# A change to a kernel

A Trainium2 kernel in Tile for eight cores. Each change is traced through the code before it is run; then its result is given, and at the end why.

## The inputs

From the reference program:

~~~python
kernel_name = 'mk_rec_standalone_d1_rec_r8_ec5f32'
_drawn_inputs = setup_float32
def setup_float32(seed: int=0):
    np.random.seed(seed)
    _w = jnp.asarray
    def _rec_inputs():
        import jax
        import jax.numpy as jnp
        _rk = jax.random.key(0)
        r_x0 = jax.random.bernoulli(jax.random.fold_in(_rk, 1), 1e-05, (1024, 12500)).astype(jnp.float32)
        r_x1 = jax.random.bernoulli(jax.random.fold_in(_rk, 2), 2e-05, (1024, 6250)).astype(jnp.float32)
        r_x2 = jax.random.bernoulli(jax.random.fold_in(_rk, 3), 5e-05, (1024, 2500)).astype(jnp.float32)
        r_x3 = jax.random.bernoulli(jax.random.fold_in(_rk, 4), 0.0001, (1024, 1250)).astype(jnp.float32)
        r_x4 = jax.random.bernoulli(jax.random.fold_in(_rk, 5), 0.0002, (1024, 625)).astype(jnp.float32)
        r_x5 = jax.random.bernoulli(jax.random.fold_in(_rk, 6), 0.0005, (1024, 250)).astype(jnp.float32)
        r_x6 = jax.random.bernoulli(jax.random.fold_in(_rk, 7), 0.001, (1024, 1000)).astype(jnp.float32)
        r_x7 = jax.random.bernoulli(jax.random.fold_in(_rk, 8), 0.002, (1024, 500)).astype(jnp.float32)
        r_x8 = jax.random.bernoulli(jax.random.fold_in(_rk, 9), 0.005, (1024, 200)).astype(jnp.float32)
        r_x9 = jax.random.bernoulli(jax.random.fold_in(_rk, 10), 0.01, (1024, 100)).astype(jnp.float32)
        return (r_x0, r_x1, r_x2, r_x3, r_x4, r_x5, r_x6, r_x7, r_x8, r_x9)
    r_x0, r_x1, r_x2, r_x3, r_x4, r_x5, r_x6, r_x7, r_x8, r_x9 = _rec_inputs()
    def _L0_rec_setup():
        import jax, jax.numpy as jnp
        import numpy as np
        VOCABS = [12500, 6250, 2500, 1250, 625, 250, 1000, 500, 200, 100]
        BATCH = 1024
        EMB_DIM = 64
        key = jax.random.key(0)
        inp = {}
        for i, v in enumerate(VOCABS):
            key, k_idx, k_w = jax.random.split(key, 3)
            idx = jax.random.randint(k_idx, (BATCH,), 0, v)
            inp[f'x{i}'] = jax.nn.one_hot(idx, v, dtype=jnp.float32)
            inp[f'w{i}'] = jax.random.normal(k_w, (v, EMB_DIM), dtype=jnp.float32) * 0.05
        return inp
    _L0_rec_all = _L0_rec_setup()
    _L0_rec_in = {k: v for k, v in _L0_rec_all.items() if k in ('w0', 'w1', 'w2', 'w3', 'w4', 'w5', 'w6', 'w7', 'w8', 'w9')}
    del _L0_rec_all
    return {'r_x0': r_x0, 'r_x1': r_x1, 'r_x2': r_x2, 'r_x3': r_x3, 'r_x4': r_x4, 'r_x5': r_x5, 'r_x6': r_x6, 'r_x7': r_x7, 'r_x8': r_x8, 'r_x9': r_x9, 'L0_rec_w0': _L0_rec_in['w0'], 'L0_rec_w1': _L0_rec_in['w1'], 'L0_rec_w2': _L0_rec_in['w2'], 'L0_rec_w3': _L0_rec_in['w3'], 'L0_rec_w4': _L0_rec_in['w4'], 'L0_rec_w5': _L0_rec_in['w5'], 'L0_rec_w6': _L0_rec_in['w6'], 'L0_rec_w7': _L0_rec_in['w7'], 'L0_rec_w8': _L0_rec_in['w8'], 'L0_rec_w9': _L0_rec_in['w9']}
def setup_float32(seed=0):
    import zlib
    import numpy as np
    out = dict(_drawn_inputs(seed))
    spreads = {}
    factors = {}
    for name, (base, spread) in spreads.items():
        noise = np.random.default_rng([zlib.crc32(name.encode()), seed]).standard_normal(out[name].shape)
        drawn = base * np.exp(spread * noise) if base else spread * noise
        out[name] = jnp.asarray(drawn.astype(out[name].dtype))
    for name, factor in factors.items():
        out[name] = (out[name] * factor).astype(out[name].dtype)
    return out
def setup_inputs():
    return {k: jnp.asarray(v).astype(jnp.bfloat16) for k, v in setup_float32(0).items()}
~~~

## The kernel

This version passes the check below.

~~~python
import math
import numpy as np
from concourse import bass, mybir
from concourse.libnrt import PhysicalAddress, get_dma_mask_from_physical, logical_to_physical_core_id
BF = mybir.dt.bfloat16
F32 = mybir.dt.float32
U32 = mybir.dt.uint32
ET = mybir.EngineType
ACTF = mybir.ActivationFunctionType
ALU = mybir.AluOpType
V = [12500, 6250, 2500, 1250, 625, 250, 1000, 500, 200, 100]
NH = 8
XW = 896
NXT = 4
NPS = 3
ROLE = [0, 6, 7, 1, 2, 3, 4, 5]
STAGED = (6, 7)
FIRST = {6: (0, 1, 4, 5), 7: (0, 4, 5)}
THEN = {6: (7, 6, 2, 3), 7: (1, 7, 2, 6, 3)}
END = 1000
def input_shard_spec():
    return {}
class Part:
    def __init__(self, table, off, g0, starts, width, lo=0, hi=None):
        self.t, self.off, self.g0, self.starts, self.width = table, off, g0, starts, width
        self.lo, self.hi = lo, hi
def plan(role):
    if role == 0:
        segs = [(0, 5), (320, 5), (640, 1)]
        parts = [(0, 0, 0, [9940 + 640 * g for g in range(4)], 640), (9, 640, 0, [0, 25, 50, 75], 25)]
    elif role <= 5:
        segs = [(512, 5), (0, 4), (256, 4)]
        base, wd, t = {1: (0, 828, 0), 2: (3312, 828, 0), 3: (6624, 829, 0), 4: (0, 782, 1), 5: (3122, 782, 1)}[role]
        parts = [(t, 0, 0, [base + wd * g for g in range(4)], wd)]
    elif role == 6:
        segs = [(0, 5), (320, 5), (640, 4)]
        parts = [
            (2, 0, 0, [0, 625, 1250, 1875], 625),
            (7, 640, 0, [0, 248], 256),
            (8, 640, 2, [0], 256),
        ]
    else:
        segs = [(0, 5), (320, 5), (640, 4)]
        parts = [
            (3, 0, 0, [0, 310, 620, 930], 320),
            (4, 320, 0, [0, 310], 320),
            (5, 320, 2, [0], 256),
            (6, 640, 0, [0, 248, 496, 744], 256),
        ]
    return segs, parts
SLOTS = {
    0: [(9, [(2, 0, 128)]), (0, [(0, 0, 128), (1, 0, 128)])],
    6: [(2, [(0, 0, 128), (1, 0, 128)]), (7, [(2, 0, 64)]), (8, [(2, 64, 32)])],
    7: [(3, [(0, 0, 128)]), (4, [(1, 0, 64)]), (5, [(1, 64, 32)]), (6, [(2, 0, 128)])],
}
SENDS = {6: [(0, 1, 192), (1, 2, 512)], 7: [(0, 4, 256)]}
def x_loads(role, h):
    segs, parts = plan(role)
    out = []
    for t, off, g0, starts, wd in parts:
        stride = starts[1] - starts[0] if len(starts) > 1 else 0
        groups = [(g0, starts, wd)]
        if h == NH - 1 and starts[-1] + wd > V[t]:
            groups = [(g0, starts[:-1], wd)] if len(starts) > 1 else []
            groups.append((g0 + len(starts) - 1, starts[-1:], V[t] - starts[-1]))
        for gg, ss, ww in groups:
            mine = [i for i, (c, n) in enumerate(segs) if c < off + ww and off < c + 64 * n]
            cuts = [[i] for i in mine]
            if role == 6 and 0 < h < 3:
                cuts = [mine]
            for cut in cuts:
                a = max(off, segs[cut[0]][0])
                c, n = segs[cut[-1]]
                b = min(off + ww, c + 64 * n)
                out.append((cut, t, a, gg, len(ss), stride, ss[0] + a - off, b - a))
    return out
def x_pads(role, h):
    segs, _ = plan(role)
    width = max(c + 64 * n for c, n in segs)
    holes = []
    for g in range(4):
        cov = sorted((a, a + wd) for _, _, a, gg, ng, _, _, wd in x_loads(role, h) if gg <= g < gg + ng)
        at = 0
        for a, b in cov + [(width, width)]:
            if a > at:
                holes.append([g, 1, at, a])
            at = max(at, b)
    if {(a, b) for _, _, a, b in holes} and all((0, 1) and sum(1 for q in holes if q[2:] == p[2:]) == 4 for p in holes):
        return [[0, 4, a, b] for a, b in sorted({(a, b) for _, _, a, b in holes})]
    return holes
def w_plan(role):
    segs, parts = plan(role)
    loads, zeroed, masks = [], set(), {}
    for t, off, g0, starts, wd in parts:
        for si, (c, n) in enumerate(segs):
            if not (c < off + wd and off < c + 64 * n):
                continue
            run, lo = 2 * n, c - off
            d = starts[1] - starts[0] if len(starts) > 1 else 0
            full = [g for g, s in enumerate(starts) if s + lo + 32 * run <= V[t]]
            if len(starts) < 4 or len(full) < len(starts):
                zeroed.add(si)
            if full:
                loads.append((si, 32 * g0, 32 * len(full), t, starts[0] + lo, d, len(full), run))
            for g in range(len(full), len(starts)):
                first = starts[g] + lo
                rows = V[t] - first
                p = 32 * (g0 + g)
                if rows >= run:
                    loads.append((si, p, rows // run, t, first, 0, 1, run))
                if rows % run:
                    loads.append((si, p + rows // run, 1, t, first + rows // run * run, 0, 1, rows % run))
            for g in range(1, len(starts)):
                dup = max(0, min(starts[g - 1] + wd, V[t]) - starts[g] - lo)
                assert dup % run == 0
                if dup:
                    masks.setdefault(si, []).append((32 * (g0 + g), dup // run))
    return loads, zeroed, masks
def phys_of(logical, node):
    return PhysicalAddress.from_phys(logical_to_physical_core_id(logical, node, trn_type="TRN2"), node_id=node)
class Track:
    def __init__(self, engines, sems):
        self.e, self.s = engines, sems
        self.n = {k: 0 for k in engines}
        self.seen = {k: {} for k in engines}
        self.wr, self.rd = {}, {}
    def wait(self, eng, token, **kw):
        sem, val, name = token
        if self.seen[eng].get(name, 0) < val:
            self.e[eng].wait_ge(sem, val, **kw)
            self.seen[eng][name] = val
    def mark(self, key, token):
        self.wr.setdefault(key, []).append(token)
    def need(self, eng, reads, writes, strict=False):
        toks = []
        for k in reads:
            toks += self.wr.get(k, [])
        for k in writes:
            toks += [t for t in self.wr.get(k, []) + self.rd.get(k, []) if strict or t[2] != eng]
        best = {}
        for t in toks:
            if t[2] == eng == "pe":
                continue
            if t[1] > best.get(t[2], (None, 0, None))[1]:
                best[t[2]] = t
        for t in best.values():
            self.wait(eng, t)
    def op(self, eng, fn, reads=(), writes=(), more=False):
        self.need(eng, reads, writes)
        inst = fn()
        self.n[eng] += 1
        inst.then_inc(self.s[eng], 1)
        tok = (self.s[eng], self.n[eng], eng)
        for k in writes:
            if more:
                self.wr.setdefault(k, []).append(tok)
            else:
                self.wr[k] = [tok]
                self.rd[k] = []
        for k in reads:
            self.rd.setdefault(k, []).append(tok)
        return tok
    def close(self):
        for k, e in self.e.items():
            left = END - self.n[k]
            assert left > 0
            e.drain().then_inc(self.s[k], left)
def kernel(tc, ins, outs):
    nc = tc.nc
    xs = [ins[f"r_x{i}"] for i in range(10)]
    ws = [ins[f"L0_rec_w{i}"] for i in range(10)]
    out = outs[0]
    eye_dram = nc.inline_tensor(np.eye(128).astype(mybir.dt.np(BF)), name="eyes")
    def dram(t, offset, pattern):
        return bass.AP(t.tensor if hasattr(t, "tensor") else t, offset, pattern)
    import contextlib
    with contextlib.ExitStack() as st:
        pool = st.enter_context(tc.sbuf_pool(name="sb", bufs=1))
        pps = st.enter_context(tc.psum_pool(name="pps", bufs=1))
        x = [pool.tile([128, 4 * XW], BF, name=f"x{h}") for h in range(NH)]
        w = pool.tile([128, 14 * 128], BF, name="w")
        wm = pool.tile([128, 3 * 640], BF, name="wm")
        msk = pool.tile([128, 4], F32, name="msk")
        mskh = pool.tile([128, 4], F32, name="mskh")
        dummy = pool.tile([128, 256], BF, name="dummy")
        w2 = pool.tile([128, 14 * 128], BF, name="wsq")
        xt = [pool.tile([128, 14 * 128], F32, name=f"xt{i}") for i in range(NXT)]
        x2 = [pool.tile([128, 14 * 256], BF, name=f"xsq{i}") for i in range(NXT)]
        eye = pool.tile([128, 128], BF, name="eye")
        raw = [pool.tile([128, 384], BF, name=f"raw{b}") for b in range(NH)]
        stg = [pool.tile([128, 896], BF, name=f"stg{b}") for b in range(NH)]
        ot = [pool.tile([128, 704], BF, name=f"ot{b}") for b in range(NH)]
        pt = pool.tile([128, 1152], F32, name="pt")
        fin = pool.tile([128, 128], BF, name="fin")
        tq = [pool.tile([128, 192], F32, name=f"tq{i}") for i in range(NH)]
        ps = [pps.tile([128, 1024], F32, name=f"ps{i}") for i in range(NPS)]
        red = pps.tile([128, 1024], F32, name="red")
        E = {"sp": nc.sync, "act": nc.scalar, "pool": nc.gpsimd, "dve": nc.vector, "pe": nc.tensor}
        S = {k: tc.alloc_semaphore(f"s_{k}", fresh=True) for k in E}
        sx = {(h, s): tc.alloc_semaphore(f"sx{h}_{s}", fresh=True) for h in range(NH) for s in range(3)}
        sw = [tc.alloc_semaphore(f"sw{s}", fresh=True) for s in range(3)]
        swp = [tc.alloc_semaphore(f"swp{s}", fresh=True) for s in range(3)]
        se = tc.alloc_semaphore("se", fresh=True)
        ssend = tc.alloc_semaphore("ssend", fresh=True)
        srecv = [tc.alloc_semaphore(f"srecv{b}", fresh=True) for b in range(NH)]
        srecl = {(b, r): tc.alloc_semaphore(f"srecl{b}_{r}", fresh=True) for b in STAGED for r in THEN[b] if r < 6}
        srece = {(b, r): tc.alloc_semaphore(f"srece{b}_{r}", fresh=True) for b in STAGED for r in SENDS}
        srecq = {NH - 1: tc.alloc_semaphore("srecq", fresh=True)}
        everything = [t[:] for t in [*x, w, wm, msk, mskh, dummy, w2, *xt, *x2, eye, *raw, *stg, *tq, *ps, red]]
        done = {(S[k], END): list(everything) for k in E}
        with tc.tile_critical(name="all", done=done):
            for arm in nc.switch_core_id(engines=list(E.values()), n=256):
                rank = arm.logical % 8
                role = ROLE[rank]
                T = Track(E, S)
                segs, _ = plan(role)
                ns = len(segs)
                j0s = [sum(n for _, n in segs[:i]) for i in range(ns)]
                slots = SLOTS.get(role, [(None, [(i, 0, 128) for i in range(ns)])])
                nsl = len(slots)
                masked = {}
                for i, (_, chunks) in enumerate(slots):
                    if chunks[0][2] < 128:
                        masked[i] = 640 * len(masked)
                loads, zeroed, masks = w_plan(role)
                wcount = [[0, 0, 0], [0, 0, 0]]
                def wcols(si, rows):
                    a = j0s[si] * 128
                    return slice(a, a + rows * 64)
                for si in sorted(zeroed):
                    sl = wcols(si, 2 * segs[si][1])
                    T.op("pool", lambda: nc.gpsimd.memset(w[:, sl].bitcast(U32), 0), writes=[("w", si)])
                def load_w(l, eng):
                    si, p0, np_, t, row, d, ng, rows = l
                    T.need(eng, [], [("w", si)] if si in zeroed else [], strict=True)
                    T.e[eng].dma_start(
                        out=w[p0 : p0 + np_, wcols(si, rows)],
                        in_=dram(ws[t], row * 64, [[d * 64, ng], [rows * 64, np_ // ng], [1, rows * 64]]),
                    ).then_inc((swp if eng == "pool" else sw)[si], 16)
                    wcount[eng == "pool"][si] += 16
                split = (len(loads) + 2) // 2 if role >= 6 else 2 if role == 0 else len(loads)
                for l in loads[:split]:
                    load_w(l, "act")
                ahead = 4
                def pad(h, eng):
                    for g, ng, a, b in x_pads(role, h):
                        p0, np_ = 32 * g, 32 * ng
                        if a % 2:
                            v = x[h][:].rearrange("p (k c) -> p k c", k=4)[p0 : p0 + np_, :, a : a + 1]
                            T.op(eng, lambda: T.e[eng].memset(v, 0.0), writes=[("xp", h)], more=True)
                            a += 1
                        if b > a:
                            v = x[h][:].bitcast(U32).rearrange("p (k c) -> p k c", k=4)[p0 : p0 + np_, :, a // 2 : b // 2]
                            T.op(eng, lambda: T.e[eng].memset(v, 0), writes=[("xp", h)], more=True)
                order = []
                def load_x(h):
                    T.need("sp", [("xp", h)], [])
                    x3 = x[h][:].rearrange("p (k c) -> p k c", k=4)
                    loads_h = x_loads(role, h)
                    for first in sorted({cut[0] for cut, *_ in loads_h}):
                        if len(order) >= ahead:
                            T.wait("sp", order[-ahead])
                        sem, name, n = sx[h, first], f"sx{h}_{first}", 0
                        for cut, t, a, g0, ng, d, c, wd in loads_h:
                            if cut[0] == first:
                                nc.sync.dma_start(
                                    out=x3[32 * g0 : 32 * (g0 + ng), :, a : a + wd],
                                    in_=dram(xs[t], h * 128 * V[t] + c, [[d, ng], [V[t], 128], [1, wd]]),
                                ).then_inc(sem, 16)
                                n += 16
                                segs_here = cut
                        order.append((sem, n, name))
                        for s in segs_here:
                            T.wr[("x", h, s)] = [order[-1]] + T.wr.get(("xp", h), [])
                T.op("dve", lambda: nc.vector.memset(dummy[:].bitcast(U32), 0), writes=["dummy"])
                def warm():
                    for i in range(15):
                        m = nc.tensor.matmul(red[:, 0:256], lhsT=dummy[:, 0:128], rhs=dummy[:], start=True, stop=True)
                    return m
                T.op("pe", warm, reads=["dummy"], writes=["r0"])
                pad(0, "dve")
                pad(1, "dve")
                if masks:
                    T.op("dve", lambda: nc.vector.memset(msk[:], 1.0), writes=["msk"])
                    T.op("dve", lambda: nc.vector.memset(mskh[:], math.sqrt(0.5)), writes=["msk"], more=True)
                    T.need("dve", ["msk"], [])
                    for si, drops in masks.items():
                        for p0, np_ in drops:
                            for m in (msk, mskh):
                                T.op("dve", lambda: nc.vector.memset(m[p0 : p0 + np_, si : si + 1], 0.0), writes=["msk"], more=True)
                if masked:
                    T.op("pool", lambda: nc.gpsimd.memset(wm[:].bitcast(U32), 0), writes=["wm"])
                    T.wait("pool", (S["pool"], T.n["pool"], "pool"))
                for h in range(NH):
                    if h > 1:
                        pad(h, "pool" if role >= 6 and h % 2 == 0 else "dve")
                    load_x(h)
                    if h == 3 and rank == 0:
                        nc.sync.dma_start(out=eye[:], in_=eye_dram[:, :]).then_inc(se, 16)
                        T.wr["eye"] = [(se, 16, "se")]
                    if h == 0:
                        for l in loads[split:]:
                            load_w(l, "pool")
                if role >= 6:
                    T.wait("pool", (S["pool"], T.n["pool"], "pool"))
                for si in range(ns):
                    T.wr[("w", si)] = [(sw[si], wcount[0][si], f"sw{si}"), (swp[si], wcount[1][si], f"swp{si}")]
                if role == 5:
                    T.op("dve", lambda: nc.vector.memset(w[0:1, wcols(1, 6)], 0.0), writes=[("w", 1)], more=True)
                for si in range(ns):
                    sl = wcols(si, 2 * segs[si][1])
                    m = dict(scale=mskh[:, si : si + 1] if si in masks else math.sqrt(0.5))
                    T.op("act", lambda: nc.scalar.activation(out=w2[:, sl], in_=w[:, sl], func=ACTF.Square, **m), reads=[("w", si), "msk"], writes=[("w2", si)])
                def mask_mul(o, si, p0, np_):
                    i = w[p0 : p0 + np_, wcols(si, 2 * segs[si][1])]
                    if si in masks:
                        return nc.vector.tensor_scalar(out=o, in0=i, scalar1=msk[p0 : p0 + np_, si : si + 1], scalar2=None, op0=ALU.mult)
                    return nc.vector.tensor_copy(out=o, in_=i)
                shared = {slots[i][1][0][0] for i in masked}
                def mask_weights(s):
                    if s in masks and s not in shared:
                        T.op("dve", lambda: mask_mul(w[:, wcols(s, 2 * segs[s][1])], s, 0, 128), reads=[("w2", s), "msk"], writes=[("w", s)], more=True)
                    for i, at in masked.items():
                        if slots[i][1][0][0] != s:
                            continue
                        ((_, p0, np_),) = slots[i][1]
                        n = 128 * segs[s][1]
                        o = wm[p0 : p0 + np_, at : at + n]
                        T.op("dve", lambda: mask_mul(o, s, p0, np_), reads=[("w", s), "msk"], writes=["wm"], more=True)
                def transpose(h, s, ja=0, jb=None):
                    c, n = segs[s]
                    jb = n if jb is None else jb
                    src = x[h][:].bitcast(F32).rearrange("p (k c) -> p k c", k=4)[:, :, c // 2 : c // 2 + 32 * n]
                    src = src.rearrange("p k (r j) -> p j k r", r=32)[:, ja:jb]
                    dst = xt[h % NXT][:, (j0s[s] + ja) * 128 : (j0s[s] + jb) * 128]
                    dst = dst.rearrange("p (j r k) -> p j k r", k=4, r=32)
                    T.op("dve", lambda: nc.vector.transpose(out=dst, in_=src), reads=[("x", h, s)], writes=[("xt", h % NXT, s), ("xt", h % NXT, s, ja)], more=ja > 0)
                def square(h, s, eng, a, b):
                    if b <= a:
                        return
                    js = range(j0s[s] + a, j0s[s] + b)
                    from_segs = [i for i in range(ns) if j0s[i] < js[-1] + 1 and js[0] < j0s[i] + segs[i][1]]
                    o = x2[h % NXT][:, js[0] * 256 : js[-1] * 256 + 256]
                    i = xt[h % NXT][:].bitcast(BF)[:, js[0] * 256 : js[-1] * 256 + 256]
                    fn = {
                        "act": lambda: nc.scalar.activation(out=o, in_=i, func=ACTF.Square),
                        "dve": lambda: nc.vector.tensor_tensor(out=o, in0=i, in1=i, op=ALU.mult),
                        "pool": lambda: nc.gpsimd.tensor_tensor(out=o, in0=i, in1=i, op=ALU.mult),
                    }[eng]
                    T.op(eng, fn, reads=[("xt", h % NXT, i) for i in from_segs], writes=[("x2", h % NXT, j) for j in js])
                def view(t, s):
                    return t.rearrange("p (j r two) -> p j r two", two=2, r=128)
                started = {}
                def products(h, which, cuts=None):
                    p = ps[h % NPS]
                    xv = view(xt[h % NXT][:].bitcast(BF), 0)
                    for s in which:
                        for i, (_, pieces) in enumerate(slots):
                            if s not in [q[0] for q in pieces]:
                                continue
                            o = p[:, 512 - 64 * (nsl - i) : 512 - 64 * (nsl - i) + 64]
                            total = sum(2 * segs[q][1] for q, _, _ in pieces)
                            for ja, jb in cuts or [(0, segs[s][1])]:
                                def go():
                                    at = started.get((h, i), 0)
                                    for j in range(j0s[s] + ja, j0s[s] + jb):
                                        for par in range(2):
                                            c = (j - j0s[s] if i in masked else j) * 128 + par * 64
                                            m = nc.tensor.matmul(
                                                o,
                                                lhsT=xv[:, j, :, par],
                                                rhs=wm[:, masked[i] + c : masked[i] + c + 64] if i in masked else w[:, c : c + 64],
                                                start=at == 0,
                                                stop=at == total - 1,
                                            )
                                            at += 1
                                    started[h, i] = at
                                    return m
                                T.op(
                                    "pe", go,
                                    reads=[("xt", h % NXT, s, ja) if cuts else ("xt", h % NXT, s), "wm" if i in masked else ("w", s)],
                                    writes=[("ps", h % NPS)], more=any(k[0] == h for k in started),
                                )
                counted = {}
                def squares(h, order, whole=True):
                    p = ps[h % NPS]
                    xv = view(x2[h % NXT][:], 0)
                    total = sum(2 * n for _, n in segs)
                    at = counted.get(h, 0)
                    for s, a, b in order:
                        if b <= a:
                            continue
                        js = range(j0s[s] + a, j0s[s] + b)
                        def go():
                            nonlocal at
                            for j in js:
                                for par in range(2):
                                    m = nc.tensor.matmul(
                                        p[:, 512:576],
                                        lhsT=xv[:, j, :, par],
                                        rhs=w2[:, j * 128 + par * 64 : j * 128 + par * 64 + 64],
                                        start=at == 0,
                                        stop=at == total - 1,
                                    )
                                    at += 1
                            return m
                        T.op(
                            "pe", go,
                            reads=[("x2", h % NXT, j) for j in js] + [("w2", s)],
                            writes=[("psq", h % NPS)], more=at > 0,
                        )
                    counted[h] = at
                    assert (at == total) == whole
                def finish_step(h):
                    n = 64 * (nsl + 1)
                    src = ps[h % NPS][:, 576 - n : 576]
                    if rank == 0:
                        T.op("act", lambda: nc.scalar.activation(out=ot[h][:, 640:704], in_=src[:, 0:64], func=ACTF.Copy), reads=[("ps", h % NPS)], writes=[("o9", h)])
                        T.op("act", lambda: nc.scalar.activation(out=stg[h][:, 0:128], in_=src[:, 64:192], func=ACTF.Copy), reads=[("ps", h % NPS), ("psq", h % NPS)], writes=[("stg", h)])
                    elif role >= 6 and h == NH - 1:
                        T.op("dve", lambda: nc.vector.tensor_copy(out=raw[h][:, 0 : n - 64], in_=src[:, 0 : n - 64]), reads=[("ps", h % NPS)], writes=[("raw", h)])
                        T.op("act", lambda: nc.scalar.activation(out=raw[h][:, n - 64 : n], in_=src[:, n - 64 : n], func=ACTF.Copy), reads=[("psq", h % NPS)], writes=[("rawq", h)])
                    else:
                        T.op("act", lambda: nc.scalar.activation(out=raw[h][:, 0:n], in_=src, func=ACTF.Copy), reads=[("ps", h % NPS), ("psq", h % NPS)], writes=[("raw", h)])
                root = phys_of(arm.logical - rank, arm.node_id_4)
                def mask_from(phys):
                    return get_dma_mask_from_physical(phys % 128, root.phys)
                def ndma(r):
                    return bin(mask_from(phys_of(arm.logical - rank + r, arm.node_id_4).phys)).count("1")
                nsent = 0
                def send(h):
                    T.need("pool", [("raw", h)], [])
                    mask = mask_from(int(arm))
                    def go(o, i, sem):
                        nonlocal nsent
                        nc.gpsimd.remote_dma(o, i, sem, ssend, root.pnc, root.rid, mask)
                        nsent += bin(mask).count("1")
                    if role < 6:
                        go(stg[h][:, role * 128 : role * 128 + 128], raw[h][:, 0:128], srecl.get((h, role), srecv[h]))
                    else:
                        for s0, n, col in SENDS[role]:
                            go(ot[h][:, col : col + 64 * n], raw[h][:, 64 * s0 : 64 * (s0 + n)], srece.get((h, role), srecv[h]))
                        q = 768 + 64 * (role - 6)
                        T.need("pool", [("rawq", h)], [])
                        go(stg[h][:, q : q + 64], raw[h][:, 64 * nsl : 64 * nsl + 64], srecq.get(h, srece.get((h, role), srecv[h])))
                def add(o, srcs, start, stop):
                    for i, m in enumerate(srcs):
                        r = nc.tensor.matmul(o, lhsT=eye[:], rhs=m, start=start and i == 0, stop=stop and i == len(srcs) - 1)
                    return r
                def arrived(sem, total, tiles):
                    nc.tensor.wait_ge(sem, total, synchronizes=[nc.tensor.lower_ap(t) for t in tiles])
                def parts_of(b):
                    sg, o = stg[b], ot[b]
                    tab = [o[:, 192 + 64 * i : 256 + 64 * i] for i in range(8)]
                    both = [sg[:, 128 * r : 128 * r + 128] for r in range(6)]
                    return tab, both, [sg[:, 768:832], sg[:, 832:896]]
                def bank(b):
                    i = (0, 1, 0, None, 1)[b]
                    return red[:, 512 * i : 512 * i + 384], [f"r{i}"], f"r{i}"
                def reduce_block(b):
                    R, before, key = bank(b)
                    tab, both, qs = parts_of(b)
                    T.need("pe", [("stg", b), ("o9", b), "eye"], before)
                    arrived(srecv[b], sum(ndma(r) * (1 + len(SENDS.get(ROLE[r], []))) for r in range(1, 8)), [stg[b][:], ot[b][:]])
                    def sums():
                        add(R[:, 0:128], both[:4], True, True)
                        add(R[:, 128:256], both[4:], True, True)
                        add(R[:, 256:320], tab, True, True)
                        return add(R[:, 320:384], qs, True, True)
                    T.op("pe", sums, writes=[key])
                def reduce_sums(b):
                    R, _, key = bank(b)
                    R = R.rearrange("p (c e) -> p c e", c=3)
                    t, o = tq[b], ot[b]
                    T.op("dve", lambda: nc.vector.tensor_reduce(out=t[:, 0:128], in_=R.rearrange("p c e -> p e c"), op=ALU.add, axis=mybir.AxisListType.X), reads=[key], writes=[("tq", b)])
                def reduce_copies(b):
                    R, _, key = bank(b)
                    R = R.rearrange("p (c e) -> p c e", c=3)
                    t, o = tq[b], ot[b]
                    T.op("act", lambda: nc.scalar.activation(out=t[:, 128:192], in_=t[:, 0:64], func=ACTF.Square, scale=math.sqrt(0.5)), reads=[("tq", b)], writes=[("tq2", b)])
                    e = T.op("act", lambda: nc.scalar.activation(out=o[:, 64:192].rearrange("p (c e) -> p c e", c=2), in_=R[:, 0:2, 0:64], func=ACTF.Copy), reads=[key, ("tq", b)], writes=[("oe", b)])
                    done.setdefault((S["act"], e[1]), []).append(ot[b][:])
                def reduce_last(b, eng):
                    t = tq[b]
                    f = T.op(eng, lambda: T.e[eng].tensor_tensor(
                        out=ot[b][:, 0:64], in0=t[:, 128:192], in1=t[:, 64:128], op=ALU.subtract,
                    ), reads=[("tq2", b), ("tq", b)], writes=[("of", b)])
                    done.setdefault((S[eng], f[1]), []).append(ot[b][:])
                def part_bank(b):
                    return (ps[2][:, 0:192], ps[2][:, 512:704], red[:, 512:704])[b - 3]
                def four(b):
                    c = 384 * (b - 3)
                    return pt[:, c : c + 384]
                def reduce_part(b):
                    tab, both, qs = parts_of(b)
                    R = part_bank(b)
                    T.need("pe", [("stg", b), ("o9", b), "eye"], ["r1"] if b == 5 else [("ps", 2), ("psq", 2)])
                    arrived(srecv[b], sum(ndma(r) * (1 + len(SENDS.get(ROLE[r], []))) for r in range(1, 8)), [stg[b][:], ot[b][:]])
                    def sums():
                        add(R[:, 0:128], both[4:], True, False)
                        add(R[:, 64:128], qs, False, False)
                        add(R[:, 0:64], tab, False, True)
                        return add(R[:, 128:192], [m[:, 0:64] for m in both[4:]], True, True)
                    T.op("pe", sums, writes=[("part", b)])
                def reduce_four(b, eng):
                    sg = stg[b]
                    T.need(eng, [("stg", b)], [])
                    T.e[eng].wait_ge(srecv[b], sum(ndma(r) * (1 + len(SENDS.get(ROLE[r], []))) for r in range(1, 8)), synchronizes=[T.e[eng].lower_ap(sg[:])])
                    T.op(eng, lambda: T.e[eng].tensor_tensor(out=four(b)[:, 0:256], in0=sg[:, 0:256], in1=sg[:, 256:512], op=ALU.add), writes=[("p0", b)])
                def reduce_two(b, eng):
                    T.op(eng, lambda: T.e[eng].tensor_tensor(out=four(b)[:, 256:384], in0=four(b)[:, 0:128], in1=four(b)[:, 128:256], op=ALU.add), reads=[("p0", b)], writes=[("p3", b)])
                def reduce_four_sums(b):
                    T.op("dve", lambda: nc.vector.tensor_tensor(out=tq[b][:, 0:128], in0=four(b)[:, 256:384], in1=part_bank(b)[:, 0:128], op=ALU.add), reads=[("p3", b), ("part", b)], writes=[("tq", b)])
                def reduce_four_copies(b):
                    t, o = tq[b], ot[b]
                    T.op("act", lambda: nc.scalar.activation(out=t[:, 128:192], in_=t[:, 0:64], func=ACTF.Square, scale=math.sqrt(0.5)), reads=[("tq", b)], writes=[("tq2", b)])
                    for c, src, key in ((64, four(b)[:, 256:320], ("p3", b)), (128, part_bank(b)[:, 128:192], ("part", b))):
                        e = T.op("act", lambda: nc.scalar.activation(out=o[:, c : c + 64], in_=src, func=ACTF.Copy), reads=[key, ("tq", b)], writes=[("oe", b, c)])
                    done.setdefault((S["act"], e[1]), []).append(o[:])
                def reduce_staged(b):
                    tab, both, qs = parts_of(b)
                    own = [m[:, 0:64] for m in both]
                    t, o = tq[b], ot[b]
                    early = FIRST[b]
                    six = [r for r in range(1, 8) if ROLE[r] >= 6]
                    sums, qsum, e0, e1, before = {
                        6: (ps[0][:, 0:64], ps[0][:, 512:576], red[:, 0:64], red[:, 64:128], [("ps", 0), ("psq", 0), "r0"]),
                        7: (red[:, 512:576], ps[1][:, 512:576], ps[1][:, 0:64], ps[2][:, 512:576], ["r1", ("part", 5), ("ps", 1), ("psq", 1), ("part", 4)]),
                    }[b]
                    T.need("pe", [("stg", b), ("o9", b), "eye"], before)
                    arrived(srecv[b], sum(ndma(r) for r in range(1, 8) if ROLE[r] in early), [stg[b][:]])
                    T.op("pe", lambda: add(e1, own[4:], True, True), writes=[("e1", b)])
                    def first():
                        add(e0, [own[r] for r in early if r < 4], True, False)
                        add(qsum, [both[r][:, 64:128] for r in early], True, False)
                        return add(sums, [own[r] for r in early] + [tab[7]], True, False)
                    T.op("pe", first, writes=[("sums", b), ("qsum", b)])
                    if b == NH - 1:
                        e = T.op("act", lambda: nc.scalar.activation(out=o[:, 128:192], in_=e1, func=ACTF.Copy), reads=[("e1", b)], writes=[("oe1", b)])
                        done.setdefault((S["act"], e[1]), []).append(o[:])
                    held = []
                    for role_ in THEN[b]:
                        r = ROLE.index(role_)
                        if role_ >= 6:
                            mine = tab[1:5] if role_ == 7 else [tab[0], *tab[5:7]]
                            arrived(srece[b, role_], ndma(r) * (len(SENDS[role_]) + (b not in srecq)), [o[:], stg[b][:]])
                            m = T.op("pe", lambda: add(sums, mine, False, False), writes=[("sums", b)], more=True)
                            done.setdefault((S["pe"], m[1]), []).append(o[:])
                            continue
                        last = role_ == THEN[b][-1]
                        arrived(srecl[b, role_], ndma(r), [stg[b][:]])
                        T.op("pe", lambda: add(sums, [own[role_]], False, last), writes=[("sums", b)], more=True)
                        if last:
                            T.op("act", lambda: nc.scalar.activation(out=t[:, 128:192], in_=sums, func=ACTF.Square, scale=math.sqrt(0.5)), reads=[("sums", b)], writes=[("tq2", b)])
                        held.append(role_)
                        if role_ == 2:
                            continue
                        def then():
                            add(e0, [own[r] for r in held], False, last)
                            return add(qsum, [both[r][:, 64:128] for r in held], False, False)
                        T.op("pe", then, writes=[("qsum", b), ("es", b)], more=True)
                        held.clear()
                    dst = fin if b == NH - 1 else o
                    if b == NH - 1:
                        e = T.op("act", lambda: nc.scalar.activation(out=dst[:, 64:128], in_=e0, func=ACTF.Copy), reads=[("es", b)], writes=[("oe", b)])
                    else:
                        e = T.op("act", lambda: nc.scalar.activation(out=o[:, 64:192], in_=red[:, 0:128], func=ACTF.Copy), reads=[("es", b), ("e1", b)], writes=[("oe", b)])
                    done.setdefault((S["act"], e[1]), []).append(dst[:])
                    if b in srecq:
                        arrived(srecq[b], sum(ndma(r) for r in six), [stg[b][:]])
                    T.op("pe", lambda: add(qsum, qs, False, True), writes=[("qsum", b)], more=True)
                    f = T.op("dve", lambda: nc.vector.tensor_tensor(out=dst[:, 0:64], in0=t[:, 128:192], in1=qsum, op=ALU.subtract), reads=[("qsum", b), ("tq2", b)], writes=[("of", b)])
                    done.setdefault((S["dve"], f[1]), []).append(dst[:])
                def prepare(h, s):
                    transpose(h, s)
                    if h == 0:
                        mask_weights(s)
                N = [n for _, n in segs]
                cut, more = 4, 1 if role >= 6 else 0
                runs = {}
                for h in range(NH - 1):
                    prepare(h, 0)
                    square(h, 0, "pool", 0, cut)
                    if rank and h == 2:
                        send(0)
                    prepare(h, 1)
                    square(h, 1, "act", more, N[1])
                    soon = h == NH - 2 and role >= 6
                    if soon:
                        squares(h - 1, runs[h - 1][:-1], False)
                    products(h, [0])
                    if h:
                        squares(h - 1, runs[h - 1][-1:] if soon else runs[h - 1])
                        finish_step(h - 1)
                        if rank and h > 1:
                            send(h - 1)
                    runs[h] = [(0, 0, cut), (1, more, N[1]), (0, cut, N[0] + more), (2, 0, N[2])]
                    products(h, [1])
                    prepare(h, 2)
                    square(h, 0, "dve", cut, N[0] + more)
                    half = 2 if h == NH - 2 and role else 0
                    if role < 6:
                        square(h, 2, "dve", 0, half)
                    square(h, 2, "act", half, N[2])
                    products(h, [2])
                    if rank == 0:
                        if h >= 6:
                            reduce_last(h - 6, "dve")
                        if h >= 5:
                            reduce_sums(h - 5)
                            reduce_copies(h - 5)
                        if h >= 4:
                            reduce_block(h - 4)
                h = NH - 1
                for s in range(3):
                    if s == 2 and role >= 6:
                        transpose(h, s, 0, 2)
                        transpose(h, s, 2, 4)
                        continue
                    prepare(h, s)
                    if s == 0 and role >= 6:
                        square(h - 1, 2, "dve", 0, 2)
                if role == 0:
                    square(h, 0, "pool", 0, 2)
                    square(h, 0, "act", 2, 5)
                    square(h, 1, "dve", 0, 2)
                    square(h, 2, "dve", 0, 1)
                    reduce_part(3)
                    products(h, [0])
                    squares(h - 1, runs[h - 1])
                    products(h, [1])
                    square(h, 1, "act", 2, 5)
                    finish_step(h - 1)
                    products(h, [2])
                    reduce_last(h - 6, "dve")
                    reduce_sums(h - 5)
                    reduce_copies(h - 5)
                    reduce_four(3, "pool")
                    reduce_two(3, "pool")
                    reduce_four(5, "pool")
                    reduce_two(5, "pool")
                    reduce_four(4, "dve")
                    squares(h, [(0, 2, 5), (0, 0, 2), (1, 0, 2), (2, 0, 1), (1, 2, 5)])
                    reduce_last(2, "dve")
                    reduce_four_sums(3)
                    finish_step(h)
                    reduce_two(4, "dve")
                    reduce_four_copies(3)
                    reduce_part(4)
                    reduce_part(5)
                    reduce_four_sums(4)
                    reduce_last(3, "dve")
                    reduce_four_sums(5)
                    reduce_four_copies(4)
                    reduce_last(4, "dve")
                    reduce_four_copies(5)
                    reduce_last(5, "dve")
                    reduce_staged(6)
                    reduce_staged(7)
                elif role < 6:
                    square(h, 0, "pool", 0, 2)
                    square(h, 0, "act", 2, 5)
                    square(h, 1, "pool", 0, 1)
                    square(h, 1, "dve", 1, 2)
                    square(h, 2, "dve", 0, 3)
                    squares(h - 1, runs[h - 1])
                    products(h, [0])
                    products(h, [1])
                    square(h, 1, "act", 2, 4)
                    finish_step(h - 1)
                    send(h - 1)
                    square(h, 2, "act", 3, 4)
                    squares(h, [(0, 2, 5), (0, 0, 2)], False)
                    products(h, [2])
                    squares(h, [(1, 2, 4), (1, 1, 2), (1, 0, 1), (2, 3, 4), (2, 0, 3)])
                    finish_step(h)
                    send(h)
                else:
                    square(h, 0, "pool", 0, 1)
                    square(h, 0, "act", 2, 5)
                    square(h, 0, "act", 1, 2)
                    square(h, 1, "pool", 0, 1)
                    square(h, 1, "dve", 2, 3)
                    square(h, 2, "dve", 0, 3)
                    squares(h - 1, runs[h - 1][:-1], False)
                    products(h, [0])
                    squares(h - 1, runs[h - 1][-1:])
                    finish_step(h - 1)
                    send(h - 1)
                    square(h, 1, "pool", 1, 2)
                    squares(h, [(0, 2, 5)], False)
                    products(h, [1])
                    square(h, 1, "act", 3, 5)
                    square(h, 2, "act", 3, 4)
                    squares(h, [(0, 1, 2), (0, 0, 1)], False)
                    products(h, [2], [(0, 2), (2, 4)])
                    squares(h, [(1, 2, 3), (1, 3, 5), (1, 0, 1), (2, 3, 4), (2, 0, 3), (1, 1, 2)])
                    finish_step(h)
                    send(h)
                if rank:
                    nc.gpsimd.wait_ge(ssend, nsent)
                T.close()
        for arm in tc.SwitchCoreId([ET.SP], n=256):
            if arm.logical % 8 == 0:
                for b, c, src in [*((b, 0, ot[b][:]) for b in range(NH - 1)), (NH - 1, 128, ot[NH - 1][:, 128:704]), (NH - 1, 0, fin[:])]:
                    nc.sync.dma_start(out=dram(out, 128 * b * 704 + c, [[704, 128], [1, src.shape[-1]]]), in_=src)
~~~

## The check

Each version is built for the chip and then run in the instruction-level simulator with its race detector on. The run must end, and the outputs must be finite and agree with the reference within bounds. A version can fail by a data race, a semaphore race, a deadlock, NaN or inf, wrong values, a read of memory that it has not written, or a refusal by the build. The simulator fills memory that was never written with NaN and refuses most reads of bytes that still belong to an earlier tile. Tile gives a tile its slot at its first write; tiles of one tag take their slots in the order in which the code first writes them, while other ready work may be reordered; a deadlock over slots is found when the kernel is built.

## Change 1, to the kernel above

~~~diff
--- before.py
+++ after.py
@@ -16,7 +16,8 @@
 ROLE = [0, 6, 7, 1, 2, 3, 4, 5]
 STAGED = (6, 7)
 FIRST = {6: (0, 1, 4, 5), 7: (0, 4, 5)}
-THEN = {6: (7, 6, 2, 3), 7: (1, 7, 2, 6, 3)}
+THEN = {6: (7, 6, 2, 3), 7: (1, 7, 6, 2, 3)}
+EARLY = {6: 64, 7: 192}
 END = 1000
 def input_shard_spec():
     return {}
@@ -411,6 +412,10 @@
                         )
                     counted[h] = at
                     assert (at == total) == whole
+                def copy_early(h):
+                    n, a = 64 * (nsl + 1), EARLY[role]
+                    T.wait("act", (S["pe"], T.n["pe"], "pe"))
+                    T.op("act", lambda: nc.scalar.activation(out=raw[h][:, 0:a], in_=ps[h % NPS][:, 576 - n : 576 - n + a], func=ACTF.Copy), writes=[("raw", h)])
                 def finish_step(h):
                     n = 64 * (nsl + 1)
                     src = ps[h % NPS][:, 576 - n : 576]
@@ -418,7 +423,8 @@
                         T.op("act", lambda: nc.scalar.activation(out=ot[h][:, 640:704], in_=src[:, 0:64], func=ACTF.Copy), reads=[("ps", h % NPS)], writes=[("o9", h)])
                         T.op("act", lambda: nc.scalar.activation(out=stg[h][:, 0:128], in_=src[:, 64:192], func=ACTF.Copy), reads=[("ps", h % NPS), ("psq", h % NPS)], writes=[("stg", h)])
                     elif role >= 6 and h == NH - 1:
-                        T.op("dve", lambda: nc.vector.tensor_copy(out=raw[h][:, 0 : n - 64], in_=src[:, 0 : n - 64]), reads=[("ps", h % NPS)], writes=[("raw", h)])
+                        a = EARLY[role]
+                        T.op("dve", lambda: nc.vector.tensor_copy(out=raw[h][:, a : n - 64], in_=src[:, a : n - 64]), reads=[("ps", h % NPS)], writes=[("raw", h)], more=True)
                         T.op("act", lambda: nc.scalar.activation(out=raw[h][:, n - 64 : n], in_=src[:, n - 64 : n], func=ACTF.Copy), reads=[("psq", h % NPS)], writes=[("rawq", h)])
                     else:
                         T.op("act", lambda: nc.scalar.activation(out=raw[h][:, 0:n], in_=src, func=ACTF.Copy), reads=[("ps", h % NPS), ("psq", h % NPS)], writes=[("raw", h)])
@@ -555,10 +561,17 @@
                         held.append(role_)
                         if role_ == 2:
                             continue
-                        def then():
-                            add(e0, [own[r] for r in held], False, last)
+                        def e0_add():
+                            return add(e0, [own[r] for r in held], False, last)
+                        def q_add():
                             return add(qsum, [both[r][:, 64:128] for r in held], False, False)
-                        T.op("pe", then, writes=[("qsum", b), ("es", b)], more=True)
+                        if last and b in srecq:
+                            T.op("pe", q_add, writes=[("qsum", b)], more=True)
+                            arrived(srecq[b], sum(ndma(r) for r in six), [stg[b][:]])
+                            T.op("pe", lambda: add(qsum, qs, False, True), writes=[("qsum", b)], more=True)
+                            T.op("pe", e0_add, writes=[("es", b)], more=True)
+                        else:
+                            T.op("pe", lambda: (e0_add(), q_add())[1], writes=[("qsum", b), ("es", b)], more=True)
                         held.clear()
                     dst = fin if b == NH - 1 else o
                     if b == NH - 1:
@@ -566,9 +579,8 @@
                     else:
                         e = T.op("act", lambda: nc.scalar.activation(out=o[:, 64:192], in_=red[:, 0:128], func=ACTF.Copy), reads=[("es", b), ("e1", b)], writes=[("oe", b)])
                     done.setdefault((S["act"], e[1]), []).append(dst[:])
-                    if b in srecq:
-                        arrived(srecq[b], sum(ndma(r) for r in six), [stg[b][:]])
-                    T.op("pe", lambda: add(qsum, qs, False, True), writes=[("qsum", b)], more=True)
+                    if b not in srecq:
+                        T.op("pe", lambda: add(qsum, qs, False, True), writes=[("qsum", b)], more=True)
                     f = T.op("dve", lambda: nc.vector.tensor_tensor(out=dst[:, 0:64], in0=t[:, 128:192], in1=qsum, op=ALU.subtract), reads=[("qsum", b), ("tq2", b)], writes=[("of", b)])
                     done.setdefault((S["dve"], f[1]), []).append(dst[:])
                 def prepare(h, s):
@@ -692,6 +704,7 @@
                     products(h, [1])
                     square(h, 1, "act", 3, 5)
                     square(h, 2, "act", 3, 4)
+                    copy_early(h)
                     squares(h, [(0, 1, 2), (0, 0, 1)], False)
                     products(h, [2], [(0, 2), (2, 4)])
                     squares(h, [(1, 2, 3), (1, 3, 5), (1, 0, 1), (2, 3, 4), (2, 0, 3), (1, 1, 2)])
~~~

### Trace

1. The hunks, in order.
   - Constants: `THEN[7]` becomes `(1, 7, 6, 2, 3)`. New `EARLY = {6: 64, 7: 192}`.
   - `copy_early(h)`: an ACT copy from `ps[h % NPS]` to `raw[h][:, 0:a]`, with a hand-written `T.wait` on PE, no `reads=`, and `writes=[("raw", h)]`.
   - `finish_step`, roles 6 and 7, h=7: the DVE copy now covers `a : n-64` and uses `more=True`.
   - `reduce_staged`: `then` is split into `e0_add` and `q_add`. For b=7 the `srecq` wait and the closing `qs` add move before `e0_add`. For b=6 the old order stays.
   - Final schedule, roles 6 and 7: `copy_early(h)` sits after `square(h, 2, "act", 3, 4)`, before two `squares` pieces and `products(h, [2], ...)`.

2. `THEN`. `srecl` is created for `r in THEN[b] if r < 6`; for b=7 that is {1, 2, 3}, as before. `srece` does not depend on the order. `FIRST[7]` is (0, 4, 5), so roles 1, 2, 3 are still the remainder. Role 3 is still last, so `last` and the stop on `sums` land on it. No semaphore total changes.

3. `held` for b=7. Role 1: held=[1], and the else branch runs `e0_add` and `q_add`, then clears. Roles 7 and 6 take the `continue` after adding to `sums`. Role 2: held=[2], continue. Role 3: held=[2, 3], last. Then come `q_add` (stop False), `arrived(srecq[7], ...)`, the `qs` add (stop True), and `e0_add` with stop=last=True. Lambdas run inside `T.op` before `held.clear()`, so they see the full list. `e0` receives 0, 1, 2, 3; `qsum` receives roles 0, 4, 5, 1, 2, 3 and both `qs`. Sums are complete.

4. Can the moved `srecq` wait hang? The senders are ranks 1 and 2, whose Pool `send(7)` waits only on their own `raw` and `rawq`. Rank 0 gates nothing there. `srecq` still has one waiter, now earlier in the same PE stream. No cycle.

5. Banks in `reduce_staged(7)`: `sums` is `red` bank 1, `qsum` is `ps[1]` bank 1, `e0` is `ps[1]` bank 0, `e1` is `ps[2]` bank 1. After the `qs` add, DVE may read `ps[1]` bank 1 while PE's `e0_add` writes `ps[1]` bank 0. Different banks, so no conflict. ACT's Square reads `red` bank 1, which PE leaves alone after the last `sums` add. ACT copies `e0` after `("es", b)`. `fin` columns 0:64 (DVE) and 64:128 (ACT) are disjoint. For b=6, `b not in srecq` keeps the closing add. Closed.

6. `copy_early` columns at h=7, where `ps[7 % 3]` is `ps[1]`.
   - Role 6: nsl=3, n=256, a=64. It reads columns 320:384, slot 0 (table 2), fed by segments 0 and 1.
   - Role 7: nsl=4, n=320, a=192. It reads 256:448, slots 0 to 2 (tables 3, 4, 5), fed by segments 0, 1, 1.
   Are they final? `products(h, [0])` and `products(h, [1])` are both issued before, and the copy waits for `(S["pe"], T.n["pe"], "pe")`, the increment of the last PE op so far, `products(h, [1])`. Yes. Later `start` matmuls of segment 2 clear bits, not data (the Trainium skill's PSUM page), and those groups are complete, so values hold.

7. Coverage of `raw[7]`. Role 6: ACT 0:64, DVE 64:192, ACT 192:256. Role 7: ACT 0:192, DVE 192:256, ACT 256:320. The copy sets `wr[("raw", 7)] = [act]`, and DVE appends with `more=True`. `send` needs `("raw", h)` on Pool, so it waits for both. The send is safe. fp32 PSUM read and bf16 SBUF write are legal for ACT.

8. What follows the copy on PE? `squares(h, [(0, 1, 2), (0, 0, 1)], False)` writes `p[:, 512:576]`. `ps` is [128, 1024] fp32, 4 KiB, two banks; column 512 begins bank 1. The copy reads bank 0. No conflict here.

9. Next is `products(h, [2], [(0, 2), (2, 4)])`. Its output is `p[:, 512 - 64 * (nsl - i) : ...]`. Role 6: slots 1 and 2, columns 384:512. Role 7: slot 3, columns 448:512. All in `ps[1]` bank 0, the bank that ACT is reading. Bytes are disjoint, but the Trainium skill's PSUM page says TensorE write against ScalarE read on one bank and quadrant collides even for disjoint columns, that hardware does not arbitrate, and that PSUM must be guarded by bank. All four quadrants are shared: both accesses span 128 partitions.

10. Is there an order between the two? `need("pe", ...)` for writes `[("ps", 1)]` gathers `wr` and `rd` of that key. `rd` was emptied by the first `products(7, [0])` (`more` false then). `copy_early` passes no `reads`, so it adds nothing to `rd[("ps", 1)]`. The `wr` tokens are PE's own and are left out by `t[2] != eng`.

11. Is there an indirect order? PE before that point reads `x2` pieces (0, 1, 2) and (0, 0, 1), squared by ACT and Pool earlier; the ACT square `(h, 0, 1, 2)` precedes the copy in ACT's queue. `products([2])` reads `("xt", 1, 2, 0)`, then `("xt", 1, 2, 2)`, both DVE transposes, plus weights written long before. None carries an ACT count at or above the copy's. In the other direction, the copy waits only for PE through `products(h, [1])`, which precedes `products([2])`. So neither side waits for the other.

12. Can they meet in time? ACT must first run squares of 512 and 256 elements and then the copy. PE needs only 4 more `squares` matmuls if their inputs are ready, then writes bank 0. An overlap is plausible, and no wait excludes it. The first PE wait that covers the copy would be on a later ACT token, and the closing `squares` only need ACT squares issued before the copy.

13. A second place: `finish_step` on DVE reads `ps[1]` bank 0 (`reads=[("ps", 1)]`), waiting on PE tokens only. The ACT copy of the same bank is unordered with it as well, and read against read also collides by that page. It is much later, so less likely to meet in time.

14. Does the surrounding code treat bank order as necessary? `reduce_staged(6)` lists `("ps", 0)` before writing columns 0:64, although rank 0's earlier read covered 384:512 of that bank. So a wait stands there for disjoint columns, and the new copy has no equivalent.

15. Weighing. The reordering in `reduce_staged`, the semaphore totals and the `raw` coverage close. The remaining fault is `copy_early`: an ACT read of `ps[1]` bank 0 with no ordering against PE's segment-2 writes in that bank, on roles 6 and 7. Values would otherwise be right, so the expected failure is a PSUM bank conflict reported as a race. The doubt is whether disjoint columns are flagged whenever unordered.

Verdict before the run: it fails with a data race (chance of passing: 20 in 100).

### Result

The version failed with a data race.

~~~text
concourse.bass_interp.WorkerRaceCondition: Worker process crashed during simulation: 2 (exit code 1), 3 (exit code 1)
Worker 2 raised bass_rust.PsumBankConflict: PSUM bank conflict (core 1): Activation READ(ps1_158) and the earlier PE WRITE(ps1_158) both use PSUM bank 2, partitions 0-31, and nothing orders them: the earlier instruction is PE instruction #507 and engine Activation is only synchronized with PE instructions through #489. Two engines may not access one 2048-byte PSUM bank within the same 32-partition quadrant at the same time, reads included and whether or not their bytes overlap (here partitions 0-127 on PE and 0-127 on Activation): the bank is one single-ported RAM per partition and the hardwar [cut]
Prior Instruction I-5071 :  PE Matmult out=[dt.float32@ps1_158_set+448:[[1024, 128], [1, 64]]] in=[dt.bfloat16@wm_109_set+960:[[1920, 128], [1, 64]], dt.bfloat16@xt3_117_set+3073:[[3584, 128], [2, 128]]] start_tensor_calc=False stop_tensor_calc=False tile_size=(128, 128) tile_position=(0, 0)  layer=timed_kernel
Current Instruction I-5049 : ACT Activation wait:S[s_pe]>=60 out=[dt.bfloat16@raw7_130_set:[[384, 128], [1, 64]]] in=[dt.float32@ps1_158_set+320:[[1024, 128], [1, 64]], 0, 1, 0] func=ActivationFunctionType.Copy  update:S[s_act]++1 layer=timed_kernel
Prior Instruction Traceback:
File "kernel.py", line 709, in kernel
products(h, [2], [(0, 2), (2, 4)])
File "kernel.py", line 380, in products
T.op(
File "kernel.py", line 151, in op
inst = fn()
~~~

## Trying a fix

Steps 9 and 10 found it. Core 1 (role 6) has PE's I-5071 writing `ps1_158+448`, slot 2 of `products(h, [2], ...)`, while ACT's I-5049 (`S[s_pe]>=60`) reads `+320`, both in bank 2. The copy must record its read, so that PE waits; role 7 shares the line.

~~~diff
--- before.py
+++ after.py
@@ -416,5 +416,5 @@
                     n, a = 64 * (nsl + 1), EARLY[role]
                     T.wait("act", (S["pe"], T.n["pe"], "pe"))
-                    T.op("act", lambda: nc.scalar.activation(out=raw[h][:, 0:a], in_=ps[h % NPS][:, 576 - n : 576 - n + a], func=ACTF.Copy), writes=[("raw", h)])
+                    T.op("act", lambda: nc.scalar.activation(out=raw[h][:, 0:a], in_=ps[h % NPS][:, 576 - n : 576 - n + a], func=ACTF.Copy), reads=[("ps", h % NPS)], writes=[("raw", h)])
                 def finish_step(h):
                     n = 64 * (nsl + 1)
~~~

`rd[("ps", 1)]` now holds the ACT token, so PE waits for the copy before its segment-2 matmuls. The copy needs only earlier PE work, so no cycle arises. DVE's later read is ordered too: its `("raw", 7)` write already waits for that token. Counts and space stay the same. The remaining risk is a fault in the reordered `reduce_staged(7)` that this one hid; its banks and waits recount cleanly. Chance of passing: 90 in 100.

The patched version passed the check.

The run confirms that, with the copy's read recorded, no race is reported; the pass was in the simulator, as the patched version was not run on a chip. It cures the fault: PE must wait for ACT to leave the bank before it starts segment 2. Given up is the overlap of the early copy with those matmuls. The hand-written `T.wait` in `copy_early` is now redundant. The reordering in `reduce_staged(7)` ran only together with the rest.

## Why change 1 failed

The deciding rule, on the Trainium skill's PSUM page and in the message, is that two engines may not use one bank and quadrant at once, whichever bytes they touch. Before the change `finish_step` made the only copy out of that bank at h=7, and its `reads=[("ps", h % NPS)]` held DVE until PE's last product was done.

A chip would be harmed wherever the two overlap in time: the PSUM page measures an error status and wrong data for colliding reads. Not run on a chip.

The trace in hindsight. The trace's forecast was right, and steps 9 and 10 decided it.

Step 13 is false: "waiting on PE tokens only". The DVE copy has `writes=[("raw", h)]`; `need` also collects `wr[("raw", 7)]`, which holds the ACT copy's token, so DVE waits for that copy. There is no second fault here, and the patched version keeps this wait.

Step 11 is false in its key: "`("xt", 1, 2, 0)`". With h=7 and `NXT` = 4, 7 % 4 = 3, so the key is `("xt", 3, 2, 0)`. The tokens are DVE transposes either way, so the finding stands.

The result settles step 15's doubt: disjoint columns left unordered are reported.

To carry over. When a copy out of PSUM is moved before later matmuls into the same bank, check that a wait orders those matmuls after the read (here, by recording the read under the key they look up), or that they write another bank or other quadrants; disjoint columns do not help.
